# A change to a kernel

A Trainium2 kernel in raw Bass. Each change is traced through the code before it is run; then its result is given, and at the end why.

## The inputs

The reference program's inputs, by name, type and shape:

~~~text
L0_attn_a_hidden_states: float32 [2, 1024, 128]
L0_attn_a_Wq: float32 [128, 256]
L0_attn_a_Wk: float32 [128, 256]
L0_attn_a_Wv: float32 [128, 1024]
L0_attn_a_Wo: float32 [1024, 128]
L0_attn_b_rkv_w: float32 [768, 128]
L0_attn_b_out_w: float32 [128, 256]
L0_attn_b_time_decay: float32 [128]
L0_attn_b_time_first: float32 [128]
L0_attn_b_time_decay_rev: float32 [128]
L0_attn_b_time_first_rev: float32 [128]
L0_ffn_wqkv: float32 [2, 128, 1536]
L0_ffn_q_scale: float32 [2, 64]
L0_ffn_k_scale: float32 [2, 64]
L0_ffn_wo: float32 [2, 512, 128]
L0_ffn_ln_g: float32 [2, 128]
L0_ffn_ln_b: float32 [2, 128]
L0_ffn_w1: float32 [2, 128, 682]
L0_ffn_b1: float32 [2, 682]
L0_ffn_w2: float32 [2, 341, 128]
L0_ffn_b2: float32 [2, 128]
~~~

## The kernel

This version passes the check below. Parts that the changes do not touch are left out, as marked.

~~~python
import math
from contextlib import ExitStack
import numpy as np
import concourse.bass as bass
from concourse import mybir
B, N, D = 2, 1024, 128
P = 128
NT = N // P
TOK = B * N
CH = 512
NCH = TOK // CH
LN_EPS = 1e-5
AH, AF, AV = 16, 16, 64
HG = 4
# ... lines 15 to 22 stand in the diff
HC = [(c * P, min(P, HID - c * P)) for c in range(-(-HID // P))]
NG = DEPTH * NT
# ... lines 25 to 35 left out
GELU_SET = "gelu_and_others"
EXP_SET = "natural_log_exp_and_others"
# ... lines 38 to 47 stand in the diff
    none = np.full((WIN, WIN), NEG)
    mask = np.zeros((P, NT, P), np.float32)
    for t in range(NT):
        mask[:WIN, t] = np.concatenate([own, prev if t else none], axis=1)
        mask[WIN:, t] = np.concatenate([prev, own], axis=1)
    half = np.arange(0, DH, 2, dtype=np.float32)
# ... lines 54 to 59 left out
    scale = base[None, :].astype(np.float64) ** power[:, None].astype(np.float64)
    scale = np.concatenate([scale, scale], axis=-1)
# ... lines 62 to 67 left out
def build(nc, t_in, out):
    nc.disable_value_cache = True
    ctx = ExitStack()
    with ctx:
        def sem(name):
            return ctx.enter_context(nc.semaphore(name))
        def at_least(eng, s, value):
# ... lines 75 to 88 stand in the diff
        ln_inv = sb("ln_inv", [P, 2, CH])
        wqkv = sb("wqkv", [P, DEPTH, 3 * INNER])
        mask = sb("mask", [P, NT, P], BF16)
        rot = sb("rot", [P, DEPTH, 4, NT, DH])
        gains = sb("gains", [P, 2, DEPTH, DH])
        dram = nc.dram_tensor("parts_dram", [2, 3, AH * AF, TOK], BF16, kind="Internal").ap()
        ld_x, ld_const = sem("ld_x"), sem("ld_const")
        ld_tab, ld_qkv, tab_done = sem("ld_tab"), sem("ld_qkv"), sem("tab_done")
        set_up, x_turned, x_in = sem("set_up"), sem("x_turned"), sem("x_in")
# ... lines 98 to 100 left out
        st = sem("stored")
        def y0_chunk(c):
            b, h = divmod(c * CH, N)
            return y0[:, b, 1 + h:1 + h + CH]
# ... lines 105 to 138 left out
        def ln_vector(dve, n):
# ... lines 140 to 145 left out
            dve.wait_ge(ln_done, NCH * (n + 1))
        def normalise(n, eng):
            {nc.tensor: ln_tensor, nc.scalar: ln_scalar, nc.vector: ln_vector}[eng](eng, n)
        def add_stream(dve):
            for c in range(NCH):
                dve.tensor_tensor(x_chunk(c), x_chunk(c), y0_chunk(c), ALU.add).then_inc(ln_added, 1)
        y_done = sem("y_done")
# ... lines 153 to 159 stand in the diff
            for c in range(NCH):
                sp.dma_start(x_tok[:, 4 * c:4 * c + 4, :],
                             t_in["x"].rearrange("b (t p) d -> p (b t) d", p=P)[:, 4 * c:4 * c + 4, :])\
                    .then_inc(ld_x, 16)
                if c == 0:
                    sp.dma_start(square[:, :, :], t_in["square"]).then_inc(ld_const, 16)
                    sp.dma_start(identB[:, :], t_in["identB"]).then_inc(ld_const, 16)
                    sp.dma_start(cols[:, :], t_in["cols"]).then_inc(ld_const, 16)
# ... lines 168 to 181 left out
        def scale_tables(pool):
            pool.wait_ge(ld_tab, 16 * (3 + 2 * DEPTH))
            HF = DH // 2
# ... lines 185 to 190 left out
        def turn_input(pe):
            pe.wait_ge(ld_const, 48)
            pe.wait_ge(ld_x, 16 * NCH)
            for c in range(NCH):
                for k in range(4):
                    last = pe.transpose(ps[c][:, k * P:(k + 1) * P], x_tok[:, 4 * c + k, :], ident)
                last.then_inc(x_turned, 1)
        def copy_input(act):
            act.wait_ge(set_up, 4)
            for c in range(NCH):
                act.wait_ge(x_turned, c + 1)
                act.copy(x_chunk(c), ps[c][:, :]).then_inc(x_in, 1)
        with ExitStack() as s0:
# ... lines 204 to 210 stand in the diff
            ffn(nc, t_in, sb, ps, F, call, y0, y_done, ident, centre, mean, identB, eps_col, cols, at_least,
                wqkv, mask, rot, ld_tab, ld_qkv, tab_done,
                lambda eng: normalise(n, eng))
        run_ffn(0, 1)
        rwkv(nc, t_in, sb, sem, ps, xT, y0, cols, r_x,
             lambda eng: normalise(2, eng), lambda eng, c: eng.wait_ge(ln_done, 2 * NCH + c + 1))
        run_ffn(1, 3)
        store_out(nc, sb, sem, ps, out, xT, ident, st, add_stream,
                  lambda e, c: e.wait_ge(ln_added, NCH + c + 1))
def store_out(nc, sb, sem, ps, out, xT, ident, st, add_stream, x_ready):
    turned, copied = sem("out_turned"), sem("out_copied")
    with ExitStack() as stack:
        o_tok = sb("o_tok", [P, TOK // P, D], stack=stack)
        with nc.Block() as block:
            @block.tensor
            def _(pe):
                for c in range(NCH):
                    x_ready(pe, c)
                    for k in range(4):
                        b, t = divmod(4 * c + k, NT)
                        last = pe.transpose(ps[c][:, k * P:(k + 1) * P], xT[:, b, t * P:(t + 1) * P], ident)
# ... lines 232 to 245 left out
            def _(sp):
                for c in range(NCH):
                    sp.wait_ge((copied, copied2)[c % 2], c // 2 + 1)
# ... lines 249 to 311 stand in the diff
                    def put_out(c):
                        sp.wait_ge(p3_done, 4 * (c + 1))
                        for g in range(4):
                            sp.dma_start(parts[g // 2, :, (g % 2) * P:(g % 2 + 1) * P, c * CH:(c + 1) * CH]
# ... lines 316 to 318 left out
                    sp.dma_start(wqk[:, 0, :], t_in["a_wq"]).then_inc(ld_w, 16)
# ... lines 320 to 328 left out
                    sp.wait_ge(parts_out[0], 128)
                    sp.wait_ge(parts_out[1], 128)
# ... lines 331 to 358 stand in the diff
                        act.wait_ge(r1_done, u + 1)
                        act.copy(part[:, u % 4, 1, (u // 4) % 2, :], rest[:, u % 2, :]).then_inc(p2_done, 1)
                    start["copy_input"](act)
                    normalise(act)
                    for u in range(NQK):
# ... lines 364 to 377 stand in the diff
                        dve.wait_ge(p2_done, u + 1)
                        dve.tensor_tensor(part[:, u % 4, 2, (u // 4) % 2, :], rest[:, u % 2, :],
                                          part[:, u % 4, 1, (u // 4) % 2, :], ALU.subtract).then_inc(p3_done, 1)
                    normalise(dve)
# ... lines 382 to 589 stand in the diff
        p_turned p_out_lo p_out_hi pv_done o_out_0 o_out_1 wo_done mid_done h2_in centred squared var_done
        var_log var_inv normed affine hid_mm gelu_done hid_done w2_done""".split()
    return {n: sem("f_" + n) for n in names}
def ffn(nc, t_in, sb, ps, S, call, y0, y_done, ident, centre, mean, identB, eps_col, cols, at_least,
        wqkv, mask, rot, ld_tab, ld_qkv, tab_done, normalise):
    G0 = call * NG
    with ExitStack() as stack:
        def s(name, shape, dt=F32):
            return sb(f"{name}_{call}", shape, dt, stack)
        y1 = s("y1", [P, B, 1 + N])
        wo = s("wo", [P, INNER // P, D])
# ... lines 601 to 626 left out
        BP = B * P
# ... lines 628 to 632 left out
        turn_bank = ps[5:7]
# ... lines 634 to 651 left out
        def known(eng, value):
            return value if isinstance(value, int) else eng.snap(value)
# ... lines 654 to 667 left out
        with nc.Block() as block:
            @block.sync
            def _(sp):
                def load_wo(l):
                    sp.dma_start(wo[:, :, :], t_in["wo"][l].rearrange("(c p) n -> p c n", p=P))\
                        .then_inc(S["ld_wo"], 16)
                def load_w1(l):
                    sp.dma_start(w1[:, :], t_in["w1"][l]).then_inc(S["ld_w1"], 16)
                def load_w2(l):
                    full = HID // P
# ... lines 678 to 688 left out
                last = NT + 2
# ... lines 690 to 707 left out
            def _(pe):
                def stage(g, par, on1, on2, on3, on4):
# ... lines 710 to 717 left out
                    def project(b, parts=(0, 1, 2)):
# ... lines 719 to 722 left out
                        for k in parts:
                            bank = (*qk_bank, v_bank)[k]
# ... lines 725 to 730 left out
                            last = pe.matmul(bank[:, :], h[:, par, b, :],
# ... lines 732 to 735 left out
                    def similar(b):
# ... lines 737 to 746 left out
                        for hh in range(4):
                            o = hh * P
                            q, k_, kp = qT[:, par2, b, hh], kT[:, par2, b, hh], kT[:, 1 - par2, b, hh]
                            for half in range(2):
                                rows, bank = slice(half * DH, half * DH + DH), sim_bank[half]
# ... lines 752 to 780 left out
                    def attend(b, m, slot):
                        w(pe, "p_out_lo", 2 * m + b + 1)
                        mixed(pe, m, slot)
                        if b == 0:
                            w(pe, "mid_done", m)
                        else:
                            w(pe, "o_out_0", m + 1)
                            if on4:
                                at_least(pe, y_done, G0 + g4 + 1)
                        for pr in range(HEADS // 2):
                            if pr == HEADS // 4:
                                w(pe, "p_out_hi", 2 * m + b + 1)
                            for half, vals in enumerate((v_mix, v_nat)):
                                for sub in range(2):
                                    hd = 2 * pr + sub
                                    last = pe.matmul(
                                        m_bank[sub * DH:(sub + 1) * DH, pr * P + half * WIN:pr * P + (half + 1) * WIN],
                                        vals[:, slot, b, hd * DH:(hd + 1) * DH],
                                        probT[:, b, hd, half * WIN:(half + 1) * WIN],
                                        start=True, stop=True, skip_group_check=True)
                        last.then_inc(S["pv_done"], 1)
# ... lines 802 to 955 left out
            def _(dve):
# ... lines 957 to 959 left out
                def stage(g, par, on1, on2, on3, on4):
# ... lines 961 to 984 left out
                    def rotate(b, k):
# ... lines 986 to 991 left out
                        HF = DH // 2
# ... lines 993 to 1128 left out
    S = {n: sem("r_" + n) for n in names}
    with ExitStack() as stack:
        def s(name, shape, dt=F32):
            return sb("r_" + name, shape, dt, stack)
# ... lines 1133 to 1332 left out
    for at, name in ((COL_LN_G, "L0_ffn_ln_g"), (COL_LN_B, "L0_ffn_ln_b"), (COL_B2, "L0_ffn_b2")):
# ... lines 1334 to 1351 left out
    t_in = {k: nc.dram_tensor(f"in_{k}", a.shape, mybir.dt.from_np(a.dtype), kind="ExternalInput").ap()
            for k, a in arrays.items()}
# ... lines 1354 to 1357 left out
~~~

## The check

Each version is built for the chip and then run in the instruction-level simulator with its race detector on. The run must end, and the outputs must be finite and agree with the reference within bounds. A version can fail by a data race, a semaphore race, a deadlock, NaN or inf, wrong values, a read of memory that it has not written, or a refusal by the build. The simulator fills memory that was never written with NaN and refuses most reads of bytes that still belong to an earlier tile.

## Change 1, to the kernel above

~~~diff
--- before.py
+++ after.py
@@ -15,8 +15,6 @@
 NHG = AH // HG
 PAIRS = [(0, 0), (0, 1), (0, 2), (1, 0), (1, 1), (2, 0)]
 KROWS = AF * len(PAIRS)
-UNITS = [(j, i) for j in range(NT) for i in range(j + 1)]
-NU = len(UNITS)
 DEPTH, HEADS, DH, WIN = 2, 8, 64, 64
 INNER = HEADS * DH
 HID = int(D * 4 * 2 / 3)
@@ -38,10 +36,13 @@
 def shape_constants():
     ident = np.eye(P, dtype=np.float32)
     mean = np.full((P, P), 1.0 / D, np.float32)
-    ones = np.ones((P, P), np.float32)
     m, n = np.arange(P)[:, None], np.arange(P)[None, :]
     causal = (m <= n).astype(np.float32)
-    square = np.stack([ident, ident - mean, mean, ones, causal], axis=1)
+    weight = np.full((P, P), 2.0, np.float32)
+    weight[9::9, 0] = 1.0
+    for h in range(HG):
+        weight[32 * h:32 * h + 27:9, 1] = 1.0
+    square = np.stack([ident, ident - mean, mean, weight, causal], axis=1)
     q, k = np.arange(WIN)[:, None], np.arange(WIN)[None, :]
     own = np.where(k <= q, 0.0, NEG)
     prev = np.where(k >= q, 0.0, NEG)
@@ -75,14 +76,15 @@
             if isinstance(value, int) and value <= 0:
                 return
             eng.wait_ge(s, value)
-        ps = [ctx.enter_context(nc.psum_tensor(f"bank{i}", [P, CH], F32)) for i in range(8)]
+        bank = ctx.enter_context(nc.psum_tensor("bank", [P, 8, CH], F32))
+        ps = [bank[:, i, :] for i in range(8)]
         def sb(name, shape, dt=F32, stack=None):
             return (stack or ctx).enter_context(nc.sbuf_tensor(name, shape, dt))
         xT = sb("xT", [P, B, N])
         y0 = sb("y0", [P, B, 1 + N])
         square = sb("square", [P, 5, P])
         identB = sb("identB", [P, P], BF16)
-        ident, centre, mean, ones, causal = (square[:, k, :] for k in range(5))
+        ident, centre, mean, weight, causal = (square[:, k, :] for k in range(5))
         cols = sb("cols", [P, COLS])
         eps_col = sb("eps_col", [P, 3])
         ln_sqr = sb("ln_sqr", [P, 2, CH])
@@ -153,7 +155,7 @@
         a_x = sem("a_x")
         r_x = sem("r_x")
         x_ready = [lambda e, c: e.wait_ge(x_in, c + 1),
-                   lambda e, c: e.wait_ge(a_x, 2 * B * NHG + 2),
+                   lambda e, c: e.wait_ge(a_x, 2 * B * NHG),
                    lambda e, c: e.wait_ge(ln_added, c + 1),
                    lambda e, c: e.wait_ge(r_x, c + 1)]
         def load_first(sp):
@@ -204,7 +206,7 @@
             x_tok = sb("x_tok", [P, TOK // P, D], stack=s0)
         start = dict(load_first=load_first, load_tables=load_tables, set_constants=set_constants,
                      scale_tables=scale_tables, turn_input=turn_input, copy_input=copy_input)
-        linear_attention(nc, t_in, sb, sem, ps, dram, xT, y0, ident, ones, causal, eps_col,
+        linear_attention(nc, t_in, sb, sem, bank, ps, dram, xT, y0, ident, causal, weight, eps_col,
                          a_x, at_least, y0_chunk, ln_done, lambda eng: normalise(0, eng), start)
         F = ffn_sems(sem)
         def run_ffn(call, n):
@@ -249,63 +251,92 @@
                     sp.dma_start(out.rearrange("b (t p) d -> p (b t) d", p=P)[:, 4 * c:4 * c + 4, :],
                                  o_tok[:, 4 * c:4 * c + 4, :]).then_inc(st, 16)
                 sp.wait_ge(st, 16 * NCH)
-def linear_attention(nc, t_in, sb, sem, ps, parts, xT, y0, ident, ones, causal, eps_col,
+def linear_attention(nc, t_in, sb, sem, bank, ps, parts, xT, y0, ident, causal, weight, eps_col,
                      a_x, at_least, y0_chunk, ln_done, normalise, start):
     NV = AV + 1
-    NS, NA = 3, 4
+    XF, XE, REACH = 1 + AF, 1 + AF + (1 + AF) // 2, 1 + (1 + AF) // 2
+    XM, REST = P // REACH, 32
+    PARTS_OF = ((0, XM), (XM, XF))
+    PAIR, HALF = 2, P // 2
+    NIT = B * NHG
+    ALL = NIT * NT
     ld_w, ld_wo = sem("a_ld_w"), sem("a_ld_wo")
     proj, p1_done, r1_done, p2_done, p3_done = (sem("a_proj"), sem("a_p1_done"), sem("a_r1_done"),
                                                 sem("a_p2_done"), sem("a_p3_done"))
     parts_out = [sem("a_parts_out_0"), sem("a_parts_out_1")]
-    stacked, v_copied = sem("a_stacked"), sem("a_v_copied")
-    v_proj, v_by_act, v_by_dve, v_ones = sem("a_v_proj"), sem("a_v_by_act"), sem("a_v_by_dve"), sem("a_v_ones")
-    scored, squared, weighed, diagonal = sem("a_scored"), sem("a_squared"), sem("a_weighed"), sem("a_diagonal")
-    prefixed, prefix_used = sem("a_prefixed"), sem("a_prefix_used")
-    z_in, z_inv, y_out = sem("a_z_in"), sem("a_z_inv"), sem("a_y_out")
+    stacked, ones_in, pads_in, state_clear = sem("a_stacked"), sem("a_ones_in"), sem("a_pads_in"), sem("a_state_clear")
+    tok_proj, tok_by_act, tok_by_dve, x_wrapped = (sem("a_tok_proj"), sem("a_tok_by_act"), sem("a_tok_by_dve"),
+                                                   sem("a_x_wrapped"))
+    scored, squared, masked = sem("a_scored"), sem("a_squared"), sem("a_masked")
+    fq_in, fk_in, f_turned, f_main_out, f_rest_turned, f_rest_out = (
+        sem("a_fq_in"), sem("a_fk_in"), sem("a_f_turned"), sem("a_f_main_out"), sem("a_f_rest_turned"),
+        sem("a_f_rest_out"))
+    updated, state_out = sem("a_updated"), sem("a_state_out")
+    y_summed, z_in, z_inv, y_out = sem("a_y_summed"), sem("a_z_in"), sem("a_z_inv"), sem("a_y_out")
     y_turned, y_copied, heads_out = sem("a_y_turned"), sem("a_y_copied"), sem("a_heads_out")
-    NIT = B * NHG
+    def place(n):
+        s, j = divmod(n, NT)
+        return s, j, s % NHG
+    def queries_with(n):
+        s, j = divmod(n, NT)
+        return s * (NT - 1) + j
+    def keys_with(n):
+        s, j = divmod(n, NT)
+        return s * (NT - 1) + min(j + 1, NT - 1)
     with ExitStack() as stack:
         def s(name, shape, dt=F32):
             return sb(name, shape, dt, stack)
-        v_now = s("v_now", [P, 2, NT, HG, NV])
-        values = s("values", [P, B * NT, AH, NV])
+        values = s("values", [P, NT, AH, NV])
+        x_ext = s("x_ext", [P, NT, 2, AH, XE])
         q_stack = s("q_stack", [P, 2, HG, N], BF16)
         k_stack = s("k_stack", [P, 2, HG, N], BF16)
+        wv = s("wv", [P, AH * AV])
+        wqk = s("wqk", [P, 2, AH * AF])
         def gather(sp, it):
-            b, hg, side = it // NHG, it % NHG, it % 2
-            if not isinstance(it, int):
-                b, hg, side = sp.snap(b), sp.snap(hg), sp.snap(side)
+            b, hg = divmod(it, NHG)
             for qk, st_ in enumerate((q_stack, k_stack)):
                 for r, pair in enumerate(PAIRS):
-                    src = parts[qk, pair[qk], bass.ds(hg * (HG * AF), HG * AF), bass.ds(b * N, N)]
-                    sp.dma_start(st_[r * AF:(r + 1) * AF, bass.ds(side, 1), :, :],
-                                 src.rearrange("(h f) n -> f h n", h=HG)).then_inc(stacked, 16)
-        def copy_values_of(pool, step, side):
-            b, hg = step // NHG, step % NHG
-            pool.tensor_copy(v_now[:, side], values[:, bass.ds(b * NT, NT), bass.ds(hg * HG, HG), :])\
-                .then_inc(v_copied, 1)
-        wv = s("wv", [P, AH * AV])
-        late_by = ["act", "dve", "act", "dve"]
-        LATE = len(late_by)
-        v_late = {eng: sem("a_v_late_" + eng) for eng in sorted(set(late_by))}
-        def take_late(eng, name):
-            for n, by in enumerate(late_by):
-                if by == name:
-                    take_values(eng, 2 * B * NT - LATE + n, ps[3 + n][:, :], v_late[name])
-        def project_values(pe, v, bank):
-            b, j = divmod(v // 2, NT)
-            pe.matmul(bank, y0[:, b, 1 + j * P:1 + (j + 1) * P], wv[:, (v % 2) * CH:(v % 2 + 1) * CH],
-                      start=True, stop=True).then_inc(v_proj, 1)
-        def take_values(eng, v, bank, done):
-            eng.wait_ge(v_proj, v + 1)
-            copy = eng.copy if eng is nc.scalar else eng.tensor_copy
-            copy(values[:, v // 2, 8 * (v % 2):8 * (v % 2) + 8, 0:AV],
-                 bank.rearrange("p (h e) -> p h e", h=8)).then_inc(done, 1)
+                    sp.dma_start(st_[r * AF:(r + 1) * AF, it % 2, :, :],
+                                 parts[qk, pair[qk], hg * (HG * AF):(hg + 1) * (HG * AF), b * N:(b + 1) * N]
+                                 .rearrange("(h f) n -> f h n", h=HG)).then_inc(stacked, 16)
+        UNITS_B = 3 * NT
+        def project_tokens(pe, b, v, at):
+            t, r = divmod(v, 3)
+            moving = wqk[:, :, :].rearrange("p a n -> p (a n)") if r == 0 else wv[:, (r - 1) * CH:r * CH]
+            pe.matmul(at, y0[:, b, 1 + t * P:1 + (t + 1) * P], moving, start=True, stop=True).then_inc(tok_proj, 1)
+        def take_tokens(eng, b, v, at):
+            t, r = divmod(v, 3)
+            eng.wait_ge(tok_proj, UNITS_B * b + v + 1)
+            done = tok_by_act if eng is nc.scalar else tok_by_dve
+            if r == 0:
+                dst = x_ext[:, t].rearrange("p a h f -> p (a h) f")[:, :, 1:XF]
+                src = at.rearrange("p (h f) -> p h f", f=AF)
+                if eng is nc.scalar:
+                    eng.activation(dst, src, ACT.Copy, scale=0.5).then_inc(done, 1)
+                else:
+                    eng.tensor_scalar(dst, src, 0.5, None, ALU.mult).then_inc(done, 1)
+            else:
+                copy = eng.copy if eng is nc.scalar else eng.tensor_copy
+                copy(values[:, t, 8 * (r - 1):8 * r, 0:AV], at.rearrange("p (h e) -> p h e", h=8)).then_inc(done, 1)
+        def tokens_taken(eng, b, v):
+            n = b * UNITS_B + v
+            eng.wait_ge((tok_by_act, tok_by_dve)[n % 2], n // 2 + 1)
+        def wrap(pool, b, t):
+            tokens_taken(pool, b, 3 * t)
+            x = x_ext[:, t].rearrange("p a h f -> p (a h) f")
+            pool.tensor_copy(x[:, :, XF + 1:XE], x[:, :, 1:XE - XF]).then_inc(x_wrapped, 1)
+        def features(eng, main, rest_, x, done):
+            lead = [list(d) for d in x.ap][:-1]
+            for out, (lo, hi) in zip((main, rest_), PARTS_OF):
+                own = x[:, :, lo:hi].unsqueeze(3).to_broadcast([P, HG, hi - lo, REACH])
+                reach = bass.AP(tensor=x.tensor, offset=x.offset + lo, ap=[*lead, [1, hi - lo], [1, REACH]])
+                out = out[:, :, 0:(hi - lo) * REACH].rearrange("p h (i d) -> p h i d", d=REACH)
+                last = eng.tensor_tensor(out, own, reach, ALU.mult)
+            last.then_inc(done, 1)
         with ExitStack() as early:
-            wqk = sb("wqk", [P, 2, AH * AF], F32, early)
             part = sb("part", [P, 4, 3, 2, CH], BF16, early)
             rest = sb("rest", [P, 2, CH], F32, early)
-            NQK, NVU = 4 * NCH, 2 * B * NT - LATE
+            NQK = 4 * NCH
             with nc.Block() as block:
                 @block.sync
                 def _(sp):
@@ -331,28 +362,29 @@
                 @block.gpsimd
                 def _(pool):
                     start["set_constants"](pool)
-                    pool.memset(values[:, :, :, AV:NV], 1.0).then_inc(v_ones, 1)
-                    pool.wait_ge(v_ones, 1)
-                    pool.wait_ge(v_by_act, NT)
-                    pool.wait_ge(v_by_dve, NT)
-                    copy_values_of(pool, 0, 0)
+                    pool.memset(values[:, :, :, AV:NV], 1.0).then_inc(ones_in, 1)
+                    for at in (0, XF):
+                        pool.memset(x_ext[:, :, :, :, at:at + 1], 1.0).then_inc(ones_in, 1)
+                    for t in range(NT):
+                        wrap(pool, 0, t)
                 @block.tensor
                 def _(pe):
                     start["turn_input"](pe)
                     normalise(pe)
                     pe.wait_ge(ld_w, 48)
                     pe.wait_ge(ln_done, NCH)
-                    def values_of(v):
-                        at_least(pe, (v_by_act, v_by_dve)[v % 2], v // 2 - 1)
-                        project_values(pe, v, ps[4 + v % 4][:, :])
+                    def tokens(v):
+                        if v >= 4:
+                            tokens_taken(pe, 0, v - 4)
+                        project_tokens(pe, 0, v, ps[4 + v % 4])
                     for u in range(NQK):
                         c, g = divmod(u, 4)
                         at_least(pe, r1_done, u - 3)
-                        pe.matmul(ps[u % 4][:, :], wqk[:, g // 2, (g % 2) * P:(g % 2 + 1) * P], y0_chunk(c),
+                        pe.matmul(ps[u % 4], wqk[:, g // 2, (g % 2) * P:(g % 2 + 1) * P], y0_chunk(c),
                                   start=True, stop=True).then_inc(proj, 1)
-                        values_of(u)
-                    for v in range(NQK, NVU):
-                        values_of(v)
+                        tokens(u)
+                    for v in range(NQK, UNITS_B):
+                        tokens(v)
                 @block.scalar
                 def _(act):
                     def second(u):
@@ -364,14 +396,14 @@
                         act.wait_ge(proj, u + 1)
                         if u // 4 >= 2:
                             act.wait_ge(parts_out[(u // 4) % 2], 64)
-                        act.copy(part[:, u % 4, 0, (u // 4) % 2, :], ps[u % 4][:, :]).then_inc(p1_done, 1)
+                        act.copy(part[:, u % 4, 0, (u // 4) % 2, :], ps[u % 4]).then_inc(p1_done, 1)
                         if u >= 1:
                             second(u - 1)
                         if u % 2 == 0:
-                            take_values(act, u, ps[4 + u % 4][:, :], v_by_act)
+                            take_tokens(act, 0, u, ps[4 + u % 4])
                     second(NQK - 1)
-                    for v in range(NQK, NVU, 2):
-                        take_values(act, v, ps[4 + v % 4][:, :], v_by_act)
+                    for v in range(NQK, UNITS_B, 2):
+                        take_tokens(act, 0, v, ps[4 + v % 4])
                 @block.vector
                 def _(dve):
                     def third(u):
@@ -382,208 +414,298 @@
                     for u in range(NQK):
                         dve.wait_ge(p1_done, u + 1)
                         at_least(dve, p3_done, u - 1)
-                        dve.tensor_tensor(rest[:, u % 2, :], ps[u % 4][:, :], part[:, u % 4, 0, (u // 4) % 2, :],
+                        dve.tensor_tensor(rest[:, u % 2, :], ps[u % 4], part[:, u % 4, 0, (u // 4) % 2, :],
                                           ALU.subtract).then_inc(r1_done, 1)
                         if u >= 1:
                             third(u - 1)
                         if u % 2:
-                            take_values(dve, u, ps[4 + u % 4][:, :], v_by_dve)
+                            take_tokens(dve, 0, u, ps[4 + u % 4])
                     third(NQK - 1)
-                    for v in range(NQK + 1, NVU, 2):
-                        take_values(dve, v, ps[4 + v % 4][:, :], v_by_dve)
-        v_prefix = s("v_prefix", [P, 2, HG, NV])
-        wo_slot = s("wo_slot", [P, 2, D])
-        sq = s("sq", [P, NA, HG, P])
+                    for v in range(NQK + 1, UNITS_B, 2):
+                        take_tokens(dve, 0, v, ps[4 + v % 4])
+        wo = s("a_wo", [P, AH * AV // P, D])
+        feat_q = s("feat_q", [P, 2, HG, P])
+        feat_k = s("feat_k", [P, 2, HG, P])
+        rest_q = s("rest_q", [P, 2, HG, REST])
+        rest_k = s("rest_k", [P, 2, HG, REST])
+        f_main = s("f_main", [P, 2, HG, P])
+        f_rest = s("f_rest", [P, 2, P])
+        state = s("state", [P, 2, HG + PAIR, NV])
+        sq = s("sq", [P, 2, HG, P])
         sq_diag = s("sq_diag", [P, 2, HG, P])
         z_sum = s("z_sum", [P, 2, HG])
         z_rec = s("z_rec", [P, 2, HG])
         y_tok = s("y_tok", [P, 2, HG * AV])
         y_feat = s("y_feat", [P, 2, N])
-        score_bank = ps[0:NS]
-        y_bank = ps[3:5]
-        turn_bank = ps[5]
-        out_bank = ps[6:8]
+        score_bank = ps[0:2]
+        y_pair = bank[:, 2:4, 0:PAIR * NV]
+        main_bank, mixed_bank, state_bank, out_bank = ps[4:8]
+        rest_at, turn_at = mixed_bank[:, 0:P], mixed_bank[:, P:P + HG * AV]
+        token_bank = [ps[4], ps[7], ps[2], ps[3]]
+        def y_of(h):
+            return bank[:, 2 + h // PAIR, (h % PAIR) * NV:(h % PAIR + 1) * NV]
         with nc.Block() as block:
             @block.sync
             def _(sp):
-                def load_wo(it):
-                    sp.wait_ge(stacked, (it + 1) * (16 * 2 * len(PAIRS)))
-                    sp.wait_ge(heads_out, it * 2 + 4)
-                    hg = it % NHG if isinstance(it, int) else sp.snap(it % NHG)
-                    sp.dma_start(wo_slot[:, :, :], t_in["a_wo"][bass.ds(hg * (2 * P), 2 * P), :]
-                                 .rearrange("(c p) n -> p c n", p=P)).then_inc(ld_wo, 16)
-                load_wo(0)
+                sp.dma_start(wo[:, :, :], t_in["a_wo"].rearrange("(c p) n -> p c n", p=P)).then_inc(ld_wo, 16)
+                gather(sp, 1)
                 start["load_tables"](sp)
-                with sp.Fori(1, NIT) as it:
-                    sp.wait_ge(heads_out, it * 2 + 2)
+                for it in range(2, NIT):
+                    sp.wait_ge(scored, (it - 1) * NT)
                     gather(sp, it)
-                    load_wo(it)
             @block.gpsimd
             def _(pool):
-                def prefix_sums(step, side):
-                    uses = step * (NT - 2)
-                    if not isinstance(step, int):
-                        uses = pool.snap(uses)
-                    pool.wait_ge(v_copied, step + 1)
-                    for j in range(1, NT - 1):
-                        pool.wait_ge(prefix_used, uses + j)
-                        before = v_now[:, side, 0]
-                        if j > 1:
-                            before = v_prefix[:, (j - 1) % 2]
-                            pool.wait_ge(prefixed, uses + j - 1)
-                        pool.tensor_tensor(v_prefix[:, j % 2], before, v_now[:, side, j], ALU.add)\
-                            .then_inc(prefixed, 1)
-                def next_values(step, side):
-                    pool.wait_ge(heads_out, step * 2 + 2)
-                    copy_values_of(pool, step, side)
-                prefix_sums(0, 0)
-                next_values(1, 1)
-                prefix_sums(1, 1)
-                with pool.Fori(1, NIT // 2) as pair:
-                    for side in range(2):
-                        step = pair * 2 + side
-                        next_values(step, side)
-                        prefix_sums(step, side)
+                def key_features(n):
+                    s_, j, hg = place(n)
+                    if j == NT - 1:
+                        return
+                    b = s_ // NHG
+                    pool.wait_ge(x_wrapped, b * NT + j + 1)
+                    made = keys_with(n) - 1
+                    at_least(pool, updated, made - 1)
+                    x = x_ext[:, j, 1, hg * HG:(hg + 1) * HG, :]
+                    features(pool, feat_k[:, made % 2], rest_k[:, made % 2], x, fk_in)
+                for feat in (feat_q, feat_k):
+                    pool.memset(feat[:, :, :, XM * REACH:P], 0.0).then_inc(pads_in, 1)
+                for feat in (rest_q, rest_k):
+                    pool.memset(feat[:, :, :, (XF - XM) * REACH:REST], 0.0).then_inc(pads_in, 1)
+                for n in range(ALL):
+                    if n == ALL // B:
+                        for t in range(NT):
+                            wrap(pool, 1, t)
+                    key_features(n)
                 start["scale_tables"](pool)
             @block.tensor
             def _(pe):
-                pe.sem_inc(heads_out, 4)
-                pe.sem_inc(weighed, NA)
-                pe.sem_inc(prefix_used, 2)
-                pe.sem_inc(y_turned, 2)
-                def known(value):
-                    return value if isinstance(value, int) else pe.snap(value)
-                def scores(step, units, side, k):
-                    j, i = UNITS[k]
-                    if k == 0:
-                        pe.wait_ge(stacked, (step + 1) * (16 * 2 * len(PAIRS)))
-                    pe.wait_ge(squared, units + k + 1)
+                def scores(n):
+                    s_, j, hg = place(n)
+                    if j == 0:
+                        pe.wait_ge(stacked, (s_ + 1) * (16 * 2 * len(PAIRS)))
+                    at_least(pe, squared, n - 1)
                     for h in range(HG):
-                        last = pe.matmul(score_bank[k % NS][:, h * P:(h + 1) * P],
-                                         k_stack[0:KROWS, side, h, i * P:(i + 1) * P],
-                                         q_stack[0:KROWS, side, h, j * P:(j + 1) * P],
+                        last = pe.matmul(score_bank[n % 2][:, h * P:(h + 1) * P],
+                                         k_stack[0:KROWS, s_ % 2, h, j * P:(j + 1) * P],
+                                         q_stack[0:KROWS, s_ % 2, h, j * P:(j + 1) * P],
                                          start=True, stop=True, skip_group_check=True)
                     last.then_inc(scored, 1)
-                def attend(step, side, last_step):
-                    units, tiles, uses = (known(step * c) for c in (NU, NT, NT - 2))
-                    def turn(j):
-                        pe.wait_ge(y_out, tiles + j + 1 + 2)
-                        pe.wait_ge(y_copied, tiles + j + 1)
-                        for c in range(2):
-                            last = pe.transpose(turn_bank[:, (j % 2) * 256 + c * P:(j % 2) * 256 + (c + 1) * P],
-                                                y_tok[:, j % 2, c * P:(c + 1) * P], ident)
-                        last.then_inc(y_turned, 1)
-                    def output(half, c):
-                        pe.wait_ge(y_copied, tiles + (half + 1) * (NT // 2) + 2)
-                        pe.wait_ge(a_x, step * 2 + half + 1)
-                        last = pe.matmul(out_bank[half][:, :], wo_slot[:, c, :],
-                                         y_feat[:, c, half * CH:(half + 1) * CH], start=(c == 0), stop=(c == 1))
-                        if c == 1:
-                            last.then_inc(heads_out, 1)
-                    pe.wait_ge(v_copied, step + 1)
-                    for k, (j, i) in enumerate(UNITS):
-                        if i == 0:
-                            pe.wait_ge(y_out, tiles + j + 1)
-                            if j == 1:
-                                pe.matmul(y_bank[1][:, 0:HG * NV], ones, v_now[:, side, 0],
-                                          start=True, stop=False, skip_group_check=True)
-                            elif j:
-                                pe.wait_ge(prefixed, uses + j - 1)
-                                pe.matmul(y_bank[j % 2][:, 0:HG * NV], ones, v_prefix[:, (j - 1) % 2],
-                                          start=True, stop=False, skip_group_check=True).then_inc(prefix_used, 1)
-                        if k + NS < NU:
-                            scores(step, units, side, k + NS)
-                        elif not last_step:
-                            scores(step + 1, units + NU, 1 - side, k + NS - NU)
-                        if i == j:
-                            pe.wait_ge(diagonal, tiles + j + 1)
-                        else:
-                            pe.wait_ge(squared, units + k + 1 + NS)
-                        a = sq_diag[:, j % 2] if i == j else sq[:, k % NA]
-                        for h in range(HG):
-                            last = pe.matmul(y_bank[j % 2][:, h * NV:(h + 1) * NV], a[:, h, :],
-                                             v_now[:, side, i, h, :],
-                                             start=(j == 0 and h == 0), stop=(i == j), skip_group_check=True)
-                        last.then_inc(weighed, 1)
-                        if j >= 1 and i == 1:
-                            turn(j - 1)
-                    pe.wait_ge(ld_wo, (step + 1) * 16)
-                    output(0, 0)
-                    turn(NT - 1)
-                    output(0, 1)
-                    output(1, 0)
-                    output(1, 1)
-                for n in range(LATE):
-                    if n == 3:
-                        for k in range(NS):
-                            scores(0, 0, 0, k)
-                    project_values(pe, 2 * B * NT - LATE + n, ps[3 + n][:, :])
-                for name in sorted(v_late):
-                    pe.wait_ge(v_late[name], late_by.count(name))
-                with pe.Fori(0, NIT // 2 - 1) as pair:
-                    for side in range(2):
-                        attend(pe.snap(pair * 2 + side), side, False)
-                attend(NIT - 2, 0, False)
-                attend(NIT - 1, 1, True)
+                def own_tile(n):
+                    s_, j, hg = place(n)
+                    pe.wait_ge(masked, n + 1)
+                    at_least(pe, y_out, n)
+                    for h in range(HG):
+                        for r in range(0, P, HALF):
+                            last = pe.matmul(y_of(h)[r:r + HALF], sq_diag[:, n % 2, h, r:r + HALF],
+                                             values[:, j, hg * HG + h, :],
+                                             start=(h % PAIR == 0), stop=(j == 0), skip_group_check=True)
+                    if j == 0:
+                        last.then_inc(y_summed, 1)
+                def earlier_tiles(n):
+                    s_, j, hg = place(n)
+                    if j == 0:
+                        return
+                    i = queries_with(n)
+                    pe.wait_ge(f_main_out, i)
+                    pe.wait_ge(state_out, keys_with(n - 1))
+                    side = i % 2
+                    st = state[:, (keys_with(n - 1) - 1) % 2]
+                    for h in range(HG):
+                        for r in range(0, P, HALF):
+                            pe.matmul(y_of(h)[r:r + HALF], f_main[:, side, h, r:r + HALF], st[:, h, :],
+                                      start=False, stop=False, skip_group_check=True)
+                    pe.wait_ge(f_rest_out, i)
+                    for r in range(0, P, HALF):
+                        for p in range(PAIR):
+                            rows = slice(p * HALF, (p + 1) * HALF)
+                            last = pe.matmul(bank[r:r + HALF, 2 + p, 0:PAIR * NV], f_rest[rows, side, r:r + HALF],
+                                             st[rows, HG:HG + PAIR, :].rearrange("p h e -> p (h e)"),
+                                             start=False, stop=True, skip_group_check=True)
+                    last.then_inc(y_summed, 1)
+                def update(n):
+                    s_, j, hg = place(n)
+                    if j == NT - 1:
+                        return
+                    made = keys_with(n) - 1
+                    pe.wait_ge(fk_in, made + 1)
+                    at_least(pe, state_out, made)
+                    for h in range(HG):
+                        for r in range(0, P, HALF):
+                            pe.matmul(state_bank[r:r + HALF, h * NV:(h + 1) * NV],
+                                      feat_k[:, made % 2, h, r:r + HALF], values[:, j, hg * HG + h, :],
+                                      start=(j == 0 and h == 0), stop=(j == NT - 2), skip_group_check=True)
+                    for h in range(HG):
+                        at = (HG + h % PAIR) * NV
+                        last = pe.matmul(state_bank[REST * h:REST * (h + 1), at:at + NV],
+                                         rest_k[:, made % 2, h, :], values[:, j, hg * HG + h, :],
+                                         start=False, stop=(j == NT - 2), skip_group_check=True)
+                    last.then_inc(updated, 1)
+                def turn_features(n):
+                    if n >= ALL or n % NT == 0:
+                        return
+                    i = queries_with(n)
+                    pe.wait_ge(fq_in, i)
+                    at_least(pe, f_main_out, i - 1)
+                    for h in range(HG):
+                        last = pe.transpose(main_bank[:, h * P:(h + 1) * P], feat_q[:, i % 2, h, :], ident)
+                    last.then_inc(f_turned, 1)
+                    at_least(pe, f_rest_out, i - 1)
+                    at_least(pe, y_copied, n - 2)
+                    pe.transpose(rest_at, rest_q[:, i % 2].rearrange("p h f -> p (h f)"), ident).then_inc(f_rest_turned, 1)
+                def turn_y(n):
+                    if n < 0:
+                        return
+                    pe.wait_ge(y_out, n + 1)
+                    at_least(pe, y_copied, n)
+                    at_least(pe, f_rest_out, queries_with(n + 1))
+                    for c in range(2):
+                        last = pe.transpose(turn_at[:, c * P:(c + 1) * P], y_tok[:, n % 2, c * P:(c + 1) * P], ident)
+                    last.then_inc(y_turned, 1)
+                def output(g, c):
+                    if g < 0:
+                        return
+                    s_, half = divmod(g, 2)
+                    if c == 0:
+                        pe.wait_ge(ld_wo, 16)
+                        pe.wait_ge(y_copied, s_ * NT + (half + 1) * (NT // 2))
+                        at_least(pe, a_x, g)
+                    last = pe.matmul(out_bank, wo[:, 2 * (s_ % NHG) + c, :],
+                                     y_feat[:, c, half * CH:(half + 1) * CH], start=(c == 0), stop=(c == 1))
+                    if c == 1:
+                        last.then_inc(heads_out, 1)
+                pe.wait_ge(pads_in, 4)
+                pe.wait_ge(state_clear, 1)
+                scores(0)
+                scores(1)
+                for n in range(ALL):
+                    s_, j, hg = place(n)
+                    own_tile(n)
+                    earlier_tiles(n)
+                    update(n)
+                    turn_features(n + 1)
+                    if n + 2 < ALL:
+                        scores(n + 2)
+                    turn_y(n - 1)
+                    if j in (5, 6):
+                        output(2 * s_, j - 5)
+                    if j in (1, 2):
+                        output(2 * s_ - 1, j - 1)
+                    if n == ALL // B - 1:
+                        pe.wait_ge(y_out, n + 1)
+                        pe.wait_ge(f_main_out, queries_with(n))
+                        pe.wait_ge(a_x, 2 * s_ + 1)
+                        for v in range(UNITS_B):
+                            if v >= 4:
+                                tokens_taken(pe, 1, v - 4)
+                            project_tokens(pe, 1, v, token_bank[v % 4])
+                        for v in range(UNITS_B - 4, UNITS_B):
+                            tokens_taken(pe, 1, v)
+                turn_y(ALL - 1)
+                output(2 * NIT - 1, 0)
+                output(2 * NIT - 1, 1)
             @block.scalar
             def _(act):
-                act.sem_inc(squared, NS)
-                act.sem_inc(y_copied, 2)
-                take_late(act, "act")
-                with act.Fori(0, NIT) as it:
-                    units, tiles, outs = act.snap(it * NU), act.snap(it * NT), act.snap(it * 2)
-                    def copy_turned(j):
-                        act.wait_ge(y_turned, tiles + j + 1 + 2)
-                        act.wait_ge(heads_out, outs + 4)
-                        act.copy(y_feat[:, :, j * P:(j + 1) * P],
-                                 turn_bank[:, (j % 2) * 256:(j % 2) * 256 + 256]
-                                 .rearrange("p (c n) -> p c n", c=2)).then_inc(y_copied, 1)
-                    for k, (j, i) in enumerate(UNITS):
-                        act.wait_ge(scored, units + k + 1)
-                        act.wait_ge(weighed, units + k + 1)
-                        act.activation(sq[:, k % NA], score_bank[k % NS][:, :].rearrange("p (h n) -> p h n", h=HG),
-                                       ACT.Square, bias=eps_col[:, 2:3], scale=0.25).then_inc(squared, 1)
-                        if j >= 1 and i == min(2, j) and not (j == 1):
-                            copy_turned(j - 1)
-                        if j == 2 and i == 0:
-                            copy_turned(0)
-                    copy_turned(NT - 1)
+                def take_state(n):
+                    s_, j, hg = place(n)
+                    if j == NT - 1:
+                        return
+                    made = keys_with(n) - 1
+                    act.wait_ge(updated, made + 1)
+                    act.copy(state[:, made % 2].rearrange("p h e -> p (h e)"), state_bank[:, 0:(HG + PAIR) * NV])\
+                        .then_inc(state_out, 1)
+                def take_main(n):
+                    if n >= ALL or n % NT == 0:
+                        return
+                    i = queries_with(n)
+                    act.wait_ge(f_turned, i)
+                    act.activation(f_main[:, i % 2], main_bank.rearrange("p (h n) -> p h n", h=HG), ACT.Copy,
+                                   scale=weight[:, 0:1]).then_inc(f_main_out, 1)
+                def take_rest(n):
+                    if n >= ALL or n % NT == 0:
+                        return
+                    i = queries_with(n)
+                    act.wait_ge(f_rest_turned, i)
+                    act.activation(f_rest[:, i % 2], rest_at, ACT.Copy, scale=weight[:, 1:2]).then_inc(f_rest_out, 1)
+                def square(n):
+                    if n >= ALL:
+                        return
+                    act.wait_ge(scored, n + 1)
+                    at_least(act, masked, n - 1)
+                    act.activation(sq[:, n % 2], score_bank[n % 2].rearrange("p (h n) -> p h n", h=HG),
+                                   ACT.Square, bias=eps_col[:, 2:3], scale=0.25).then_inc(squared, 1)
+                def copy_y(n):
+                    if n < 0:
+                        return
+                    s_, j, hg = place(n)
+                    act.wait_ge(y_turned, n + 1)
+                    at_least(act, heads_out, 2 * (s_ - 1) + j // (NT // 2) + 1)
+                    act.copy(y_feat[:, :, j * P:(j + 1) * P], turn_at.rearrange("p (c n) -> p c n", c=2))\
+                        .then_inc(y_copied, 1)
+                square(0)
+                square(1)
+                for n in range(ALL):
+                    take_state(n)
+                    take_main(n + 1)
+                    take_rest(n + 1)
+                    square(n + 2)
+                    copy_y(n - 1)
+                    if n == ALL // B - 1:
+                        for v in range(0, UNITS_B, 2):
+                            take_tokens(act, 1, v, token_bank[v % 4])
+                copy_y(ALL - 1)
             @block.vector
             def _(dve):
-                dve.sem_inc(y_out, 2)
-                dve.sem_inc(a_x, 2)
-                def known(value):
-                    return value if isinstance(value, int) else dve.snap(value)
-                def add_heads(it, half):
-                    dve.wait_ge(heads_out, it * 2 + half + 1 + 4)
-                    dst = xT[:, bass.ds(known(it // NHG), 1), half * CH:(half + 1) * CH]
-                    dve.tensor_tensor(dst, dst, out_bank[half][:, :], ALU.add).then_inc(a_x, 1)
-                def normalise_step(it, first):
-                    units, tiles = known(it * NU), known(it * NT)
-                    for j in range(NT):
-                        k = UNITS.index((j, j))
-                        dve.wait_ge(squared, units + k + 1 + NS)
-                        dve.scalar_tensor_tensor(sq_diag[:, j % 2], sq[:, k % NA], 1.0,
-                                                 causal.unsqueeze(1).to_broadcast([P, HG, P]),
-                                                 ALU.add, ALU.mult).then_inc(diagonal, 1)
-                        dve.wait_ge(weighed, units + k + 1 + NA)
-                        yb = y_bank[j % 2][:, 0:HG * NV].rearrange("p (h e) -> p h e", h=HG)
-                        dve.tensor_scalar(z_sum[:, j % 2], yb[:, :, AV], 2e-12, None, ALU.add).then_inc(z_in, 1)
-                        dve.wait_ge(z_in, tiles + j + 1)
-                        dve.reciprocal(z_rec[:, j % 2], z_sum[:, j % 2]).then_inc(z_inv, 1)
-                        dve.wait_ge(z_inv, tiles + j + 1)
-                        dve.wait_ge(y_turned, tiles + j + 1)
-                        dve.tensor_tensor(y_tok[:, j % 2].rearrange("p (h e) -> p h e", h=HG), yb[:, :, 0:AV],
-                                          z_rec[:, j % 2].unsqueeze(2).to_broadcast([P, HG, AV]), ALU.mult)\
-                            .then_inc(y_out, 1)
-                        if j == 1 and not first:
-                            add_heads(known(it - 1), 1)
-                    add_heads(it, 0)
-                take_late(dve, "dve")
-                normalise_step(0, True)
-                with dve.Fori(1, NIT) as it:
-                    normalise_step(it, False)
-                add_heads(NIT - 1, 1)
+                def mask_own(n):
+                    if n >= ALL:
+                        return
+                    dve.wait_ge(squared, n + 1)
+                    at_least(dve, y_summed, n - 1)
+                    dve.scalar_tensor_tensor(sq_diag[:, n % 2], sq[:, n % 2], 1.0,
+                                             causal.unsqueeze(1).to_broadcast([P, HG, P]),
+                                             ALU.add, ALU.mult).then_inc(masked, 1)
+                def query_features(n):
+                    if n >= ALL or n % NT == 0:
+                        return
+                    s_, j, hg = place(n)
+                    i = queries_with(n)
+                    dve.wait_ge(x_wrapped, s_ // NHG * NT + j + 1)
+                    at_least(dve, f_rest_turned, i - 2)
+                    x = x_ext[:, j, 0, hg * HG:(hg + 1) * HG, :]
+                    features(dve, feat_q[:, i % 2], rest_q[:, i % 2], x, fq_in)
+                def normalise_tile(n):
+                    yb = y_pair.rearrange("p a (h e) -> p a h e", e=NV)
+                    zs, zr = (z[:, n % 2].rearrange("p (a h) -> p a h", a=2) for z in (z_sum, z_rec))
+                    dve.wait_ge(y_summed, n + 1)
+                    dve.tensor_scalar(zs, yb[:, :, :, AV], 2e-12, None, ALU.add).then_inc(z_in, 1)
+                    dve.wait_ge(z_in, n + 1)
+                    dve.reciprocal(z_rec[:, n % 2], z_sum[:, n % 2]).then_inc(z_inv, 1)
+                    dve.wait_ge(z_inv, n + 1)
+                    at_least(dve, y_turned, n - 1)
+                    dve.tensor_tensor(y_tok[:, n % 2].rearrange("p (a h e) -> p a h e", a=2, h=PAIR),
+                                      yb[:, :, :, 0:AV], zr.unsqueeze(3).to_broadcast([P, 2, PAIR, AV]), ALU.mult)\
+                        .then_inc(y_out, 1)
+                def add_heads(g):
+                    s_, half = divmod(g, 2)
+                    dve.wait_ge(heads_out, g + 1)
+                    dst = xT[:, s_ // NHG, half * CH:(half + 1) * CH]
+                    dve.tensor_tensor(dst, dst, out_bank, ALU.add).then_inc(a_x, 1)
+                dve.memset(state_bank, 0.0).then_inc(state_clear, 1)
+                mask_own(0)
+                query_features(1)
+                for n in range(ALL):
+                    s_, j, hg = place(n)
+                    mask_own(n + 1)
+                    last = n == ALL // B - 1
+                    if not last:
+                        query_features(n + 2)
+                    if j == 7:
+                        add_heads(2 * s_)
+                    if j == 3 and s_:
+                        add_heads(2 * s_ - 1)
+                    normalise_tile(n)
+                    if last:
+                        for v in range(1, UNITS_B, 2):
+                            take_tokens(dve, 1, v, token_bank[v % 4])
+                        query_features(n + 2)
+                add_heads(2 * NIT - 1)
 def ffn_sems(sem):
     names = """ld_wo ld_w1 ld_w2 set_up h_in qkv_done qk_squared v_out v_mixed_0 v_mixed_1 ss_in ss_clipped ss_log
         qk_inv qk_rotated qk_summed qk_normed qk_turned q_out k_out sim_done max_done exp_done sum_inv p_normed
~~~

### Trace

1. Hunks in order.
 - UNITS and NU removed.
 - `square` slot 3 changes from `ones` to `weight`.
 - Eight PSUM tensors become one `bank` [P, 8, CH], with `ps` as views of it.
 - `x_ready[1]` waits `a_x >= 2 * B * NHG` = 16, formerly 18.
 - The call passes `bank` and `weight`.
 - `linear_attention` preamble: new semaphores. `v_now` goes; `values` becomes [P, 8, 16, 65]; `x_ext` [P, 8, 2, 16, 25] is new; `wqk` is hoisted out of `early`.
 - Early block: Pool memsets, `wrap`, and 24 token units in banks 4 to 7.
 - Second block: quadratic features (`feat_*`, `rest_*`, `f_main`, `f_rest`), a running `state` in bank 6, y in banks 2 and 3, scores in banks 0 and 1, turns in banks 4 and 5, output in bank 7, with static loops over ALL = 64.

2. Algebra. XF = 17, REACH = 9, XE = 25, XM = 14. Main features take 14*9 = 126 columns and rest takes 3*9 = 27. `wrap` copies elements 1..7 to 18..24, seven each. The highest reach index is 16+8 = 24. `Square(0.25 s + 1) + 1` is 2 + 2x + x^2, where x is the product of the halved vectors. `weight` gives 2 at (0,0) and off the diagonal, and 1 at rows 9, 18, ... It matches. Pads 126:128 and 27:32 are memset under `pads_in`, and PE waits for 4.

3. State bank. Is every copied column written? `state` copies 6*65 = 390 columns. Rest matmuls write head h at partitions 32h, column block 4 + h%2, so partitions 0-31 of block 5 are never matmul outputs. `dve.memset(state_bank, 0.0)` with `state_clear` fills them. Each r half has its own start at j == 0 and h == 0, so all four quadrants have their bits cleared. Later rest writes with start=False overwrite, then accumulate, as the Trainium skill's PSUM page states. Closed.

4. y banks. `start=(h % PAIR == 0)` opens banks 2 and 3 for each r half. h = 1 and h = 3 find clear bits and overwrite. In `earlier_tiles` row tile 0 writes only bank 2 and row tile 64 only bank 3, so the two row tiles of K = 64 do not share a bank. The state's zero blocks keep a pair's heads apart. Closed.

5. Counts, first trips. PE n=0: `masked>=1`; DVE `mask_own(0)` needs `squared>=1`; ACT `square(0)` needs `scored>=1` from `scores(0)`. n=1: `queries_with(1)=1`, so `f_main_out>=1` comes from ACT's `take_main(1)`, after PE's `turn_features(1)` at n=0 and DVE's `query_features(1)`. `state_out>=keys_with(0)=1` comes from ACT's `take_state(0)`, after PE's `update(0)`. Closed.

6. Middle, n=31 (s=3, j=7). Pool wraps batch 1 after key_features(31) returns. DVE skips query_features(33) until its tokens are taken. PE waits `y_out>=32`, `f_main_out>=28` and `a_x>=7`; `add_heads(6)` runs at j=7 ahead of `normalise_tile(31)`, after `output(6,1)` at n=30. Banks 4, 7, 2 and 3 are then free. Values and features of batch 0 have been consumed, since `y_summed` 32 depends on them. Last trip: `add_heads(15)` makes `a_x` 16, matching the new `x_ready`, because the old initial increment of 2 is gone. Closed.

7. Bank 5 is shared by `rest_at` and `turn_at`. At trip m the rest transpose waits `y_copied>=m-1`, which covers turn_y(m-2), the last one issued. `turn_y` then waits for `f_rest_out`. PE and ACT are kept apart. Score reuse waits `squared`, bank 4 waits `f_main_out`, bank 6 waits `state_out`, and bank 7 waits `a_x`. Closed.

8. Buffers by parity. `feat_q` reuse waits `f_rest_turned>=i-2`, `feat_k` reuse `updated>=made-1`, `sq_diag` reuse `y_summed>=n-1`, and `y_tok` reuse `y_turned>=n-1`. For `gather(2)`, `scored>=8` covers all readers of side 0. Closed.

9. SBUF placement. `with ExitStack() as s0:` holds `x_tok`, and `start = dict(` is dedented, so `x_tok`'s 16*128*4 = 8192 bytes are released before `linear_attention` allocates. Its loads and transposes nevertheless run inside that function's first block, through `load_first` and `turn_input`. What lies on those bytes? Before the change, the first tensor was `v_now`, 2*8*4*65*4 = 16640 bytes, which covers all 8192. It was written first by `copy_values_of` after `v_by_act>=NT` and `v_by_dve>=NT`, well after the input was turned. `values` started beyond it.

10. Now the first tensor is `values`, 33280 bytes, so its t=0 and most of t=1 sit on `x_tok`. Pool runs `start["set_constants"](pool)` and then `pool.memset(values[:, :, :, AV:NV], 1.0).then_inc(ones_in, 1)`, which writes words 64, 129, 194, ... Word 64 is column 64 of `x_tok[:, 0, :]`. SP's `sp.dma_start(x_tok[:, 4 * c:4 * c + 4, :], ...)` writes the same word, and PE's `pe.transpose(..., x_tok[:, 4 * c + k, :], ident)` reads it after `ld_const` and `ld_x` alone. Pool waits on neither `ld_x` nor `x_turned` in the printed lines, and nobody waits on `ones_in`. The body of `set_constants` is left out; the printed user of its result, `act.wait_ge(set_up, 4)`, orders ACT after Pool and not Pool after PE. No printed line closes this overlap.

11. Could other early writes meet `x_tok`? `take_tokens` writes `values` after `tok_proj`, which follows `normalise` and hence the turned input. `x_ext` starts 33280 bytes further on, past `x_tok`. Only the ones memset is exposed. If the DMA lands later it also wipes the ones; if it lands earlier the input is damaged. Space shrinks: this function's early peak was 150784 bytes and is now 126464.

12. Weighing. Step 10 is an unordered write against a DMA write and a PE read of the same SBUF bytes, at the start of the run. A stale-tile read or wrong values would be the same fault seen later. The other dependencies close. The forecast is a data race, with the residual doubt in the unprinted `set_constants` and in the allocator reusing the released space.

Verdict before the run: it fails with a data race (chance of passing: 13 in 100).

### Result

The version failed with a data race.

~~~text
RaceCondition: Single-core race (core 0)
WRITE(values) without proper synchronization with prior op WRITE(x_tok) that updates ld_x to 16, but this WRITE only waited on ld_x >= 0. The prior op is SDMA packets on HWDGE queue of SP (qSPDynamicHW) engines 0,1,2,3,4,5,6,7,8,9,10,11,12,13,14,15 (#0 on engine 0).
Prior Instruction I-52 :  SP DMACopy out=[dt.float32@x_tok_set:[[2048, 128], [128, 4], [1, 128]]] in=[dt.float32@in_x_set:[[128, 128], [16384, 4], [1, 128]]] queue=qSPDynamicHW mode=Copy oob_is_err=True cce_op=AluOpType.bypass single_packet=False ant_dge_precooked=True  update:S[ld_x]+=16
Current Instruction I-104 :  PL Memset out=[dt.float32@values_set+64:[[8320, 128], [65, 128]]] mode=Const constant=1065353216  update:S[a_ones_in]++1
~~~

## Trying a fix

Step 10 found it: I-104, Pool's `values` memset, waited on `ld_x >= 0` against I-52's `x_tok` write. Waiting on `ln_done` orders it after loads and transposes. Likewise dropped: `load_wo`'s `stacked` wait, which kept each `gather` behind the previous one's increments; both waits are supplied.

~~~diff
--- before.py
+++ after.py
@@ -363,4 +363,5 @@
                 def _(pool):
                     start["set_constants"](pool)
+                    pool.wait_ge(ln_done, NCH)
                     pool.memset(values[:, :, :, AV:NV], 1.0).then_inc(ones_in, 1)
                     for at in (0, XF):
@@ -449,7 +450,9 @@
             def _(sp):
                 sp.dma_start(wo[:, :, :], t_in["a_wo"].rearrange("(c p) n -> p c n", p=P)).then_inc(ld_wo, 16)
+                sp.wait_ge(stacked, 16 * 2 * len(PAIRS))
                 gather(sp, 1)
                 start["load_tables"](sp)
                 for it in range(2, NIT):
+                    sp.wait_ge(stacked, it * (16 * 2 * len(PAIRS)))
                     sp.wait_ge(scored, (it - 1) * NT)
                     gather(sp, it)
~~~

`ln_done` reaches `NCH` only after all four chunks are loaded, transposed and normalised, and none of that needs the memsets, so no cycle arises. Each `gather` adds 192 to `stacked`; SP now waits for 192 times `it` before gather `it`, all already issued. No space changes. The main doubt is another fault in the second block, which the run has not yet reached, such as an unwaited use of the ones or a PSUM reuse. Chance of passing: 72 in 100.

The patched version failed with a data race.

~~~text
PsumBankConflict: PSUM bank conflict (core 0): Activation READ(bank) and the earlier PE WRITE(bank) both use PSUM bank 5, partitions 0-31, and nothing orders them: the earlier instruction is PE instruction #144 and engine Activation is only synchronized with PE instructions through #138. Two engines may not access one 2048-byte PSUM bank within the same 32-partition quadrant at the same time, reads included and whether or not their bytes overlap (here partitions 0-127 on PE and 0-127 on Activation): the bank is one single-ported RAM per partition and the hardware does not arbitrate. On trn2 the NEFF runs to completion and NRT reports TRAINIUM_NC_ERROR_TYPE_PSUM_COLLISION (NRT_EXEC_COMPLETED_WITH_ERR, code 1004), a colliding read can return corrupted data and a colliding Activation or DVE write is mostly dropped; measured for every pairing of a PE write, an Activation read or write and a DVE read or write in one block, clean across quadrants and across banks. Order the two with a semaphore wait, or put them on different banks. (neuron-cc's scheduler fences such pairs, in a pass concou
~~~

### A second try, on top of the first

The `values` and `x_tok` fault is gone; another now shows, in bank 5, which trace step 7 had called closed. The message's printed end is cut. PE #144 writes while Activation, synchronised only through PE #138, reads. Bank 5 is `mixed_bank`, holding `rest_at` and `turn_at`. In trip m, `turn_features(m + 1)` issues the rest transpose for tile m+1, four `scores` matmuls may follow, then `turn_y(m - 1)` issues two transposes: six instructions, matching 138 to 144. `turn_y(n)` waits for `f_rest_out` at `queries_with(n + 1)`, the count for tile m. In trip 1 it asks for 1, although rest transpose 2 is issued and `take_rest(2)` may be reading. It must await the count for tile n+2. For the last call that would ask for 57 of 56, so the tile is capped at `ALL`.

~~~diff
--- before.py
+++ after.py
@@ -559,5 +559,5 @@
                     pe.wait_ge(y_out, n + 1)
                     at_least(pe, y_copied, n)
-                    at_least(pe, f_rest_out, queries_with(n + 1))
+                    at_least(pe, f_rest_out, queries_with(min(n + 2, ALL)))
                     for c in range(2):
                         last = pe.transpose(turn_at[:, c * P:(c + 1) * P], y_tok[:, n % 2, c * P:(c + 1) * P], ident)
~~~

In each trip ACT runs `take_rest(m + 1)` before `copy_y(m - 1)`, and its inputs are issued before `turn_y(m - 1)`, so the stronger wait makes no cycle. At a step's edge the count is unchanged: `queries_with(8)` and `queries_with(7)` are both 7. The last two calls ask for 56, which is reached. The reverse order in bank 5 already holds through `y_copied`. Banks 0 to 4, 6 and 7 recount cleanly; a further hidden fault remains possible. Chance of passing: 84 in 100.

The patched version passed the check.

The run confirms that neither the overlap on `x_tok` nor the conflict in bank 5 is reported and that the wait capped at `ALL` ends; the patched version was not run on a chip. Both reported faults are cured. Given up: Pool's memsets beside the input, more order than `x_turned` needs, each `gather` beside the one before it, and `turn_y` beside ACT's `take_rest` of the latest rest transpose. The `stacked` waits were not tested alone. What precedes `ln_done` and `gather(0)`'s place rest on left-out lines.

## Why change 1 failed

The first fault turns on a rule from the message and the code: a reused byte needs a wait that covers the earlier DMA and its readers. Before the change, the first write to these bytes waited for `v_by_act` and `v_by_dve`, which come after the input has been turned. `x_tok` has 2048 words per partition, and 31 of the ones in `values` fall there.

A chip would be exposed too: the Trainium skill's architecture page calls unsynchronised concurrent access to the same memory a real hazard. Input words can become 1.0 before PE reads them, or the load can wipe the ones. Which happens was not run.

The second fault turns on the rule of the Trainium skill's PSUM page: two engines may not access one bank in the same quadrant at once, even at disjoint columns. Where PE's wait is what keeps them apart, as in `turn_y` here, it must therefore cover ACT's read of the latest rest transpose issued into the bank, not only the read of the one before it.

The trace in hindsight. The forecast was right, and step 10 decided it with the reported pair.

Step 7 is false: "PE and ACT are kept apart". The wait in `turn_y(m-1)` was one tile short, as the first try's run showed; the patched version waits for the tile whose rest transpose was just issued.

Step 12 is false: "The other dependencies close". Besides bank 5, `gather(2)` waits, in the printed lines, only for `scored >= 8` and adds to the same `stacked` as `gather(1)`, so `stacked >= 384` can be met by a mixture. The former `load_wo` waited on `stacked` before the next gather. No run reported this one, and the patched version holds the added waits.

The first result settles the doubts about the unprinted `set_constants` and the allocator's reuse of released space.

To carry over. When a change puts another tensor on bytes released by a stack scope, check whether the earliest writer of those bytes, even a constant memset, waits for the DMAs and readers still using the released bytes.
